# A change to a kernel

A Trainium2 kernel in raw Bass. Each change is traced through the code before it is run; then its result is given, and at the end why.

## The inputs

From the reference program:

~~~python
kernel_name = 'mk_cond_seq_d4_seqx_r2_7553a3'
~~~

The reference program's inputs, by name, type and shape:

~~~text
x: float32 [8, 512, 512]
cond_256: float32 [8, 128]
L0_cond_norm_w: float32 [512, 128]
L0_cond_up_w: float32 [4096, 512]
L0_cond_down_w: float32 [512, 2048]
L1_cond_Wd: float32 [128, 512]
L1_cond_bd: float32 [128]
L1_cond_Wu: float32 [512, 128]
L1_cond_bu: float32 [512]
L1_cond_Wdd: float32 [65536, 128]
L1_cond_bdd: float32 [65536]
L1_cond_Wdu: float32 [65536, 128]
L1_cond_bdu: float32 [65536]
L2_cond_weight: float32 [512]
L2_cond_bias: float32 [512]
L2_cond_lin_w: float32 [512, 128]
L2_cond_lin_b: float32 [512]
L3_cond_attn_gamma_w: float32 [512, 128]
L3_cond_attn_beta_w: float32 [512, 128]
L3_cond_W_q: float32 [512, 512]
L3_cond_W_k: float32 [512, 512]
L3_cond_W_v: float32 [512, 512]
L3_cond_W_o: float32 [512, 512]
L3_cond_attn_alpha_w: float32 [512, 128]
L3_cond_ffn_gamma_w: float32 [512, 128]
L3_cond_ffn_beta_w: float32 [512, 128]
L3_cond_gate_w: float32 [2048, 512]
L3_cond_hidden_w: float32 [2048, 512]
L3_cond_out_w: float32 [512, 2048]
L3_cond_out_b: float32 [512]
L3_cond_ffn_alpha_w: float32 [512, 128]
~~~

## The kernel

This version passes the check below. Parts that the changes do not touch are left out, as marked.

~~~python
from contextlib import ExitStack
import concourse.bass as bass
from concourse import mybir
F32 = mybir.dt.float32
F16 = mybir.dt.float16
BF16 = mybir.dt.bfloat16
ALU = mybir.AluOpType
ACT = mybir.ActivationFunctionType
AX = mybir.AxisListType
P = 128
NB, S, D = 8, 512, 512
C = D // P
FF = 2048
NJ = FF // P
NH, DH = 16, 32
BN = 128
PIECE = 2048
UP_PIECES = 8
# ... lines 19 to 63 left out
def layer0(nc, t, dram):
    with ExitStack() as ctx:
        def sb(name, shape, dt=F32):
            return ctx.enter_context(nc.sbuf_tensor(name, shape, dt))
        def sem(name):
            return ctx.enter_context(nc.semaphore(name))
        up_hi = sb("up_hi", [P, NJ, C, 2 * P], F16)
        up_lo = sb("up_lo", [P, NJ, C, 2 * P], F16)
# ... lines 72 to 77 left out
        h0_hi = sb("h0_hi", [P, C, S], F16)
        h0_lo = sb("h0_lo", [P, C, S], F16)
# ... lines 80 to 89 left out
        hyw_hi = sb("hyw_hi", [P, 2, HALF], F16)
        hyw_lo = sb("hyw_lo", [P, 2, HALF], F16)
        hy_out = sb("hy_out", [P, 2, NB, HY_HALF])
        cond = sb("cond", [P, NB])
        cond_hl = sb("cond_hl", [P, 2 * NB], F16)
        cond_h0 = sb("cond_h0", [P, 2 * NB], F16)
# ... lines 96 to 100 left out
        ps_u = ctx.enter_context(nc.psum_tensor("ps_u", [P, 4, S], F32))
        ps_hy = ctx.enter_context(nc.psum_tensor("ps_hy", [P, 2, S], F32))
        ps_d = ctx.enter_context(nc.psum_tensor("ps_d", [P, S], F32))
        ps_sq = ctx.enter_context(nc.psum_tensor("ps_sq", [P, S], F32))
# ... lines 105 to 160 left out
        with nc.Block() as block:
            @block.sync
            def _(sp):
# ... lines 164 to 166 left out
                for dst, src in ((t["ident"][:], "ident"), (t["pvec"][:], "pvec"), (t["bd"][:], "bd"),
                                 (t["base"][:], "base_w"), (base_b, "base_b")):
                    sp.dma_start(dst, dram[src]).then_inc(const_in, 16)
# ... lines 170 to 243 left out
            def _(pe):
# ... lines 245 to 254 left out
                def hyper(p, k):
# ... lines 256 to 258 left out
                    for m in range(HY_CHUNK):
# ... lines 260 to 263 left out
                        mm = nc.tensor.matmul(out, hyw_lo[:, k % 2, w], cond_h0[:], start=False, stop=True)
                    mm.then_inc(hy_mm, 1)
                def spread(p):
# ... lines 267 to 269 left out
                    for bank, col in ((ps_d, inv_col), (ps_sq, max_col)):
                        for k in range(4):
                            mm = nc.tensor.matmul(bank[:, k * P:(k + 1) * P],
                                                  col[:, k:k + 1].broadcast_to((P, P)), t["ident"][:],
                                                  start=True, stop=True)
                    mm.then_inc(max_spread, 1)
                def down(p, c):
# ... lines 277 to 282 left out
                    for j in range(NJ):
                        mm = nc.tensor.matmul(ps_d[:], down_q[:, j, c * P:(c + 1) * P], q[:, j, :],
                                              start=(j == 0), stop=(j == NJ - 1))
                    mm.then_inc(down_done, 1)
                def turn(b):
                    pe.wait_ge(max_step, MAX_STEPS * b + MAX_STEPS)
                    for k in range(4):
                        mm = nc.tensor.transpose(ps_sq[:, k * P:(k + 1) * P], run_max[:, k * P:(k + 1) * P],
                                                 t["ident"][:])
                    mm.then_inc(max_turned, 1)
                def batch(b, last):
                    first = isinstance(b, int) and b == 0
                    for j in range(NJ):
# ... lines 296 to 301 left out
                        for part in range(2):
                            bank = ps_u[:, 2 * (j % 2) + part, :]
                            for c in range(C):
# ... lines 305 to 310 left out
                                mm = nc.tensor.matmul(bank, lo, h0_hi[:, c, :], start=False, stop=(c == C - 1))
                        mm.then_inc(up_done, 1)
# ... lines 313 to 346 left out
                for j in range(NJ):
                    if j % 4 == 0:
                        pe.wait_ge(q_ready, 4 * (NB - 1) + j // 4 + 1)
                    for c in range(C):
                        mm = nc.tensor.matmul(ps_u[:, c, :], down_q[:, j, c * P:(c + 1) * P], q[:, j, :],
                                              start=(j == 0), stop=(j == NJ - 1))
                        if j == NJ - 1:
                            mm.then_inc(down_done, 1)
            @block.scalar
            def _(act):
# ... lines 357 to 365 left out
                def high_parts(n):
                    if not (isinstance(n, int) and n == 0):
                        act.wait_ge(up_done, NJ * n)
                    for c in range(C):
                        act.wait_ge(hf_done, C * n + (c + 1))
                        nc.scalar.activation(h0_hi[:, c, :], x_next[:, c, :], ACT.Copy).then_inc(hi_done, 1)
# ... lines 372 to 377 left out
                def piece(n):
                    act.wait_ge(ring_in[n % RING], 16 * (n // RING + 1))
                    nc.scalar.activation(up_hi[:, n, :, :].rearrange("p c f -> p (c f)"),
                                         ring[:, n % RING, :], ACT.Copy, scale=UP_SCALE).then_inc(piece_act, 1)
                def hyper_high(p, k):
# ... lines 383 to 385 left out
                    nc.scalar.activation(hyw_hi[:, k % 2, :], ring[:, k % RING, :], ACT.Copy, scale=HW_SCALE)\
# ... lines 387 to 392 left out
                def keep_max(p):
# ... lines 394 to 396 left out
                    nc.scalar.activation(y_max[:], ps_sq[:], ACT.Copy).then_inc(y_max_ready, 1)
                act.wait_ge(consts_set, 5)
                act.wait_ge(condw_in, 32)
                nc.scalar.activation(cond_hl[:, 0:NB], cond[:], ACT.Copy, scale=HC_SCALE).then_inc(cond_split, 1)
                nc.scalar.activation(cond_h0[:, 0:NB], cond[:], ACT.Copy, scale=HC_SCALE).then_inc(cond_split, 1)
                squares(0)
                act.wait_ge(cond_done, 1)
                nc.scalar.activation(t["cn"][:].rearrange("p i c b -> p (i c b)"), ps_hy[:, 0, 0:8 * C * NB],
                                     ACT.Copy).then_inc(cond_out, 1)
# ... lines 406 to 450 left out
            def _(dve):
                def add_squares(n):
# ... lines 453 to 462 left out
                    dve.sem_inc(sumsq_ready, 1)
# ... lines 464 to 472 left out
                def low_parts(n):
                    for c in range(C):
                        dve.wait_ge(hi_done, C * n + (c + 1))
                        nc.vector.tensor_tensor(h0_lo[:, c, :], x_next[:, c, :], h0_hi[:, c, :], ALU.subtract)\
                            .then_inc(h0_ready, 1)
                def piece(n):
                    dve.wait_ge(piece_act, n + 1)
                    nc.vector.scalar_tensor_tensor(out=up_lo[:, n, :, :].rearrange("p c f -> p (c f)"),
                                                   in0=ring[:, n % RING, :], scalar=UP_SCALE,
                                                   in1=up_hi[:, n, :, :].rearrange("p c f -> p (c f)"),
                                                   op0=ALU.mult, op1=ALU.subtract).then_inc(piece_dve, 1)
# ... lines 484 to 503 left out
                def hyper_low(p, k):
                    dve.wait_ge(hyw_hi_done, HY_CHUNKS * p + (k + 1))
                    nc.vector.scalar_tensor_tensor(out=hyw_lo[:, k % 2, :], in0=ring[:, k % RING, :],
                                                   scalar=HW_SCALE, in1=hyw_hi[:, k % 2, :],
                                                   op0=ALU.mult, op1=ALU.subtract).then_inc(hyw_done, 1)
# ... lines 509 to 535 left out
                def quantise(p, g):
# ... lines 537 to 545 left out
                    nc.vector.tensor_scalar(q[:, 4 * g:4 * g + 4, :], part, ROUND, ROUND,
                                            ALU.add, ALU.subtract).then_inc(q_ready, 1)
                def y_chunk(p, c, src):
# ... lines 549 to 554 left out
                    nc.vector.scalar_tensor_tensor(out=y_tmp[:], in0=src, scalar=w_mean127[:],
# ... lines 556 to 559 left out
                nc.vector.scalar_tensor_tensor(out=cond_hl[:, NB:2 * NB], in0=cond[:], scalar=HC_SCALE,
                                               in1=cond_hl[:, 0:NB], op0=ALU.mult, op1=ALU.subtract)\
# ... lines 562 to 647 left out
                    y_chunk(NB - 1, c, ps_u[:, c, :])
def layers123(nc, t, dram):
    with ExitStack() as ctx:
        def sb(name, shape, dt=F32):
            return ctx.enter_context(nc.sbuf_tensor(name, shape, dt))
        def sem(name):
            return ctx.enter_context(nc.semaphore(name))
        w_hi = sb("w_hi", [P, 4, C, D], F16)
        w_lo = sb("w_lo", [P, 4, C, D], F16)
        xa = sb("xa", [P, C, S])
        xr = sb("xr", [P, C, S])
        sq = sb("sq", [P, C, S])
        pair = sb("pair", [P, 2, S])
        total = sb("total", [P, S])
        root_col = sb("root_col", [P, 4])
        invert_col = sb("invert_col", [P, 4])
        mean = sb("mean", [P, P])
        raw = sb("raw", [P, 2 * NB, HY_HALF])
        wb = sb("wb", [P, 2, D])
        dn = sb("dn", [P, S])
        a_hi = sb("a_hi", [P, C, S], F16)
# ... lines 669 to 678 stand in the diff
        o_lo = sb("o_lo", [P, C, S], F16)
        q_max = sb("q_max", [P, 4])
        neg_max = sb("neg_max", [P, 4, 2], F16)
        halves = prob[:].rearrange("p a k s -> p (a k s)").bitcast(F16).rearrange("p (t c s) -> p t c s", t=4, c=C)
        ps_s = ctx.enter_context(nc.psum_tensor("ps_s", [P, 4, S], F32))
        ps_t = ctx.enter_context(nc.psum_tensor("ps_t", [P, 2, S], F32))
        ps_av = ctx.enter_context(nc.psum_tensor("ps_av", [P, S], F32))
        ps_m = ctx.enter_context(nc.psum_tensor("ps_m", [P, S], F32))
        w_in = [sem(f"w_in{i}") for i in range(2)]
        w_hi_done = sem("w_hi_done")
        w_lo_done = sem("w_lo_done")
        presets = sem("presets")
        x1_in = sem("x1_in")
        raw_in = sem("raw_in")
        wb_done = sem("wb_done")
        prep_mm = sem("prep_mm")
        m_free = sem("m_free")
        dn_done = sem("dn_done")
        x2_done = sem("x2_done")
        pair_done = sem("pair_done")
        total_ready = sem("total_ready")
        xc_done = sem("xc_done")
        sq_done = sem("sq_done")
        root_done = sem("root_done")
        inv_done = sem("inv_done")
        x_scaled = sem("x_scaled")
        x3_part = sem("x3_part")
        x3_done = sem("x3_done")
        a_part = sem("a_part")
        a_hi_done = sem("a_hi_done")
        a_done = sem("a_done")
        x3_stored = sem("x3_stored")
        xr_in = sem("xr_in")
        qkv_mm = sem("qkv_mm")
        qkv_hi = sem("qkv_hi")
        qkv_lo = sem("qkv_lo")
        stack_in = sem("stack_in")
        s_ready = sem("s_ready")
        max_half = sem("max_half")
        neg_hi = sem("neg_hi")
        neg_ready = sem("neg_ready")
        row_mm = sem("row_mm")
# ... lines 721 to 730 stand in the diff
        nrm_step = sem("nrm_step")
        nrm_inv = sem("nrm_inv")
        o_hi_done = sem("o_hi_done")
        o_done = sem("o_done")
        out_mm = sem("out_mm")
        x4_done = sem("x4_done")
        x4_stored = sem("x4_stored")
        STACKS = 2 * 4 * 3
        def m_use(b, k, last=False):
            return PREP_STEPS + (NH + PREP_STEPS) * b + PREP_SLOTS[k] + 1 + k
        def m_use_row(b, h, last):
            before = 0 if last else sum(s < h for s in PREP_SLOTS)
            return PREP_STEPS + (NH + PREP_STEPS) * b + h + before
        with nc.Block() as block:
            @block.sync
            def _(sp):
                sp.dma_start(xa[:], dram["y"][0]).then_inc(x1_in, 16)
                sp.dma_start(raw[:], dram["hyper_out"][:, :, :, 0, :].rearrange("a i p m -> p (a i) m"))\
                    .then_inc(raw_in, 16)
                def store_residual(n):
                    sp.wait_ge(a_part, C * n + C)
                    sp.dma_start(dram["x3"][n], xa[:]).then_inc(x3_stored, 16)
                def stack(n):
                    for part, dst, base in ((0, qs, 0), (1, ks, 4)):
                        sp.wait_ge(qkv_lo, 12 * n + base + 4)
                        for r, src in enumerate((0, 1, 0) if part == 0 else (0, 0, 1)):
                            for j in range(4):
                                sp.dma_start(dst[DH * r:DH * r + DH, j:NH:4, :],
                                             halves[DH * j:DH * j + DH, 2 * part + src, :, :])\
                                    .then_inc(stack_in, 16)
                for i in range(4):
                    if i >= 2:
                        sp.wait_ge(w_lo_done, i - 1)
                    sp.dma_start(prob[:, i % 2, :, :], dram["w_attn"][i]).then_inc(w_in[i % 2], 16)
# ... lines 765 to 767 left out
                def batch(b, last):
# ... lines 769 to 771 left out
                    for g in range(4):
                        if g == 3 and not last:
                            store_residual(b + 1)
                        sp.wait_ge(av_copied, NH * b + 4 * g + 4)
                        for i in range(3):
                            for j in range(4):
                                sp.dma_start(nrm[DH * j:DH * j + DH, g % 2, i, :],
                                             av[DH * i:DH * i + DH, g % 2, j, :]).then_inc(nrm_in[g % 2], 16)
                    if not last:
                        stack(b + 1)
                        sp.wait_ge(x3_stored, 16 * b + 32)
                    sp.wait_ge(x4_done, C * b + C)
                    sp.dma_start(dram["x4"][b], xr[:]).then_inc(x4_stored, 16)
                batch(0, False)
                with sp.Fori(1, NB - 1) as b:
                    batch(b, False)
                batch(NB - 1, True)
                sp.wait_ge(x4_stored, 16 * NB)
            @block.gpsimd
            def _(pool):
                nc.gpsimd.memset(mean[:], 1.0 / D).then_inc(presets, 1)
# ... lines 793 to 798 stand in the diff
                        src = xa
                        pool.wait_ge(x2_done, C * n + C)
                    else:
                        src = sq
                        pool.wait_ge(sq_done, 2 * n + k)
                    nc.gpsimd.tensor_tensor(pair[:], src[:, 0:2, :], src[:, 2:4, :], ALU.add).then_inc(pair_done, 1)
                    pool.wait_ge(pair_done, 3 * n + k + 1)
                    nc.gpsimd.tensor_tensor(total[:], pair[:, 0, :], pair[:, 1, :], ALU.add).then_inc(total_ready, 1)
                def normalise(b, g):
                    pool.wait_ge(nrm_in[g % 2], b * (2 * 192) + 192 * (g // 2 + 1))
                    if g >= 1:
                        pool.wait_ge(o_done, C * b + g)
                    n = nrm[:, g % 2, :, :]
                    nc.gpsimd.tensor_tensor(n[:, 0, :], n[:, 0, :], n[:, 1, :], ALU.add).then_inc(nrm_step, 1)
                    pool.wait_ge(nrm_inv, C * b + g + 1)
                    pool.wait_ge(nrm_step, 12 * b + 3 * g + 1)
                    nc.gpsimd.tensor_tensor(n[:, 0, :], n[:, 0, :], n[:, 2, :], ALU.mult).then_inc(nrm_step, 1)
                add_chunks(0, 0)
                add_chunks(0, 1)
                add_chunks(0, 2)
# ... lines 819 to 832 stand in the diff
                        if i in NORM_SLOTS:
                            normalise(b, NORM_SLOTS.index(i))
                    normalise(b, 3)
                batch(0, False)
                with pool.Fori(1, NB - 1) as b:
                    batch(b, False)
                batch(NB - 1, True)
            @block.tensor
            def _(pe):
                def prep(n, k, use):
                    pe.wait_ge(m_free, use)
                    if k == 0:
                        pe.wait_ge(x1_in, n * 16 + 16)
                        pe.wait_ge(wb_done, n + 1)
                        for c in range(C):
                            mm = nc.tensor.matmul(ps_m[:], wb[:, 0, c * P:(c + 1) * P], xa[:, c, :],
                                                  start=(c == 0), stop=(c == C - 1))
                    elif k <= C:
                        pe.wait_ge(dn_done, n + 1)
                        mm = nc.tensor.matmul(ps_m[:], wb[:, 1, (k - 1) * P:k * P], dn[:], start=True, stop=True)
                    elif k == MEAN_STEP:
                        pe.wait_ge(total_ready, 3 * n + 1)
                        mm = nc.tensor.matmul(ps_m[:], mean[:], total[:], start=True, stop=True)
                    elif (k - MEAN_STEP) % 2 == 1:
                        pe.wait_ge(total_ready, 3 * n + 2 + (k - MEAN_STEP) // 2)
                        for i in range(4):
                            mm = nc.tensor.matmul(ps_m[:, i:i + 1], total[:, i * P:(i + 1) * P], mean[:, 0:1],
                                                  start=True, stop=True)
                    else:
                        pe.wait_ge(inv_done, 2 * n + (k - MEAN_STEP) // 2)
                        for i in range(4):
                            mm = nc.tensor.matmul(ps_m[:, i * P:(i + 1) * P],
                                                  invert_col[:, i:i + 1].broadcast_to((P, P)), t["ident"][:],
                                                  start=True, stop=True)
                    mm.then_inc(prep_mm, 1)
                def three_parts(out, pairs):
                    for i, (l_hi, l_lo, r_hi, r_lo) in enumerate(pairs):
# ... lines 870 to 872 left out
                        mm = nc.tensor.matmul(out, l_lo, r_hi, start=False, stop=end)
                    return mm
                def project(n):
                    pe.wait_ge(a_done, n + 1)
                    for m in range(12):
                        i, g = m // 4, m % 4
                        if m >= 4:
                            pe.wait_ge(qkv_lo, 12 * n + m - 3)
# ... lines 881 to 889 left out
                        three_parts(ps_s[:, g, :], pairs).then_inc(qkv_mm, 1)
                def project_out(b, last):
                    pe.wait_ge(o_done, C * b + C)
                    for g in range(C):
                        if last:
                            pe.wait_ge(max_half, 2 * NH * NB)
                        else:
                            pe.wait_ge(qkv_lo, 12 * b + 12 + 9 + g)
                        cols = slice(g * P, (g + 1) * P)
                        three_parts(ps_s[:, g, :], [(w_hi[:, 3, c, cols], w_lo[:, 3, c, cols], o_hi[:, c, :],
                                                     o_lo[:, c, :]) for c in range(C)]).then_inc(out_mm, 1)
                def attend(b, last):
                    pe.wait_ge(stack_in, (16 * STACKS) * b + 16 * STACKS)
                    pe.wait_ge(qkv_lo, 12 * b + 12)
                    if not (isinstance(b, int) and b == 0):
                        pe.wait_ge(x4_done, C * b)
                    for i in range(NH + 3):
                        if i < NH:
                            for f in range(2):
                                if i >= 1:
                                    pe.wait_ge(max_half, (2 * NH) * b + 2 * i - 1 + f)
                                for qb in (2 * f, 2 * f + 1):
                                    mm = nc.tensor.matmul(ps_s[:, qb, :], qs[0:3 * DH, i, qb * P:(qb + 1) * P],
                                                          ks[0:3 * DH, i, :], start=True, stop=True)
                                mm.then_inc(s_ready, 1)
                        if i - 1 in PREP_SLOTS and not last:
                            k = PREP_SLOTS.index(i - 1)
                            prep(b + 1, k, m_use(b, k))
                        for f in range(2):
                            if 1 <= i <= NH:
                                h = i - 1
                                if f == 0:
                                    pe.wait_ge(row_ready, NH * b + h + 1)
                                for kb in (2 * f, 2 * f + 1):
                                    if not (isinstance(b, int) and (b * NH + h) * 4 + kb < 2):
                                        pe.wait_ge(exp_done, (4 * NH) * b + 4 * h + kb - 1)
# ... lines 926 to 946 stand in the diff
                            for qb in range(4):
# ... lines 948 to 954 stand in the diff
                project(0)
                def batch(b, last):
                    attend(b, last)
                    if not last:
                        project(b + 1)
                    project_out(b, last)
                batch(0, False)
                with pe.Fori(1, NB - 1) as b:
                    batch(b, False)
                batch(NB - 1, True)
            @block.scalar
            def _(act):
                def relu(n):
                    act.wait_ge(prep_mm, PREP_STEPS * n + 1)
                    nc.scalar.activation(dn[:], ps_m[:], ACT.Relu, bias=t["bd"][:]).then_inc(dn_done, 1)
                    act.wait_ge(dn_done, n + 1)
                    act.sem_inc(m_free, 1)
                def squares(n, k):
                    if k == 0:
                        act.wait_ge(xc_done, n + 1)
                    else:
                        act.wait_ge(x3_done, n + 1)
                    nc.scalar.activation(sq[:], xa[:], ACT.Square).then_inc(sq_done, 1)
                def root(n, k):
                    act.wait_ge(prep_mm, PREP_STEPS * n + MEAN_STEP + 2 + 2 * k)
                    nc.scalar.activation(root_col[:], ps_m[:, 0:4], ACT.Sqrt, bias=t["eps5" if k == 0 else "eps6"][:])\
                        .then_inc(root_done, 1)
                    act.wait_ge(root_done, 2 * n + k + 1)
                    act.sem_inc(m_free, 1)
                def a_high(n):
                    act.wait_ge(a_part, C * n + C)
# ... lines 986 to 1000 stand in the diff
                    nc.scalar.activation(o_hi[:, g, :], nrm[:, g % 2, 0, :], ACT.Copy).then_inc(o_hi_done, 1)
                def weights_high(i):
                    act.wait_ge(w_in[i % 2], 16 * (i // 2 + 1))
                    nc.scalar.activation(w_hi[:, i, :, :], prob[:, i % 2, :, :], ACT.Copy, scale=W_SCALE)\
                        .then_inc(w_hi_done, 1)
                relu(0)
                weights_high(0)
                squares(0, 0)
                weights_high(1)
                root(0, 0)
                weights_high(2)
                squares(0, 1)
                weights_high(3)
                root(0, 1)
                a_high(0)
                act.wait_ge(w_lo_done, 4)
                project(0)
                def batch(b, last):
                    if not last:
                        act.wait_ge(x3_stored, 16 * b + 16)
                        act.dma_start(xa[:], dram["y"][b + 1]).then_inc(x1_in, 16)
                        act.wait_ge(wb_done, b + 1)
                        act.dma_start(raw[:], dram["hyper_out"][:, :, :, b + 1, :].rearrange("a i p m -> p (a i) m"))\
                            .then_inc(raw_in, 16)
                    for i in range(NH + 3):
                        if not last:
                            if i - 1 in SQUARE_SLOTS:
                                squares(b + 1, SQUARE_SLOTS.index(i - 1))
                            if i == HIGH_SLOT:
                                a_high(b + 1)
                        if 1 <= i <= NH:
# ... lines 1032 to 1040 stand in the diff
                            h = i - 3
                            act.wait_ge(av_mm, NH * b + h + 1)
                            if h % 4 == 0 and not (isinstance(b, int) and b * NH + h < 8):
                                act.wait_ge(nrm_step, 12 * b + (3 * (h // 4) - 3))
                            nc.scalar.activation(av[:, (h // 4) % 2, h % 4, :], ps_av[0:3 * DH, :], ACT.Copy)\
                                .then_inc(av_copied, 1)
                        if not last:
                            if i - 1 == PREP_SLOTS[0]:
                                relu(b + 1)
                            if i - 1 in PREP_SLOTS[MEAN_STEP + 1::2]:
                                root(b + 1, (PREP_SLOTS.index(i - 1) - MEAN_STEP) // 2)
                        if i < NH:
                            act.wait_ge(row_mm, NH * b + i + 1)
                            nc.scalar.activation(qs[3 * DH:3 * DH + 2, i, :], ps_m[0:2, :], ACT.Copy)\
                                .then_inc(row_ready, 1)
                            act.wait_ge(row_ready, NH * b + i + 1)
                            act.sem_inc(m_free, 1)
                        if 1 <= i <= NH:
                            h = i - 1
# ... lines 1060 to 1067 stand in the diff
                        project(b + 1)
                    o_high(b, 3)
                batch(0, False)
                with act.Fori(1, NB - 1) as b:
                    batch(b, False)
                batch(NB - 1, True)
            @block.vector
            def _(dve):
                def adapter_weights(n):
                    dve.wait_ge(raw_in, n * 16 + 16)
                    if not (isinstance(n, int) and n == 0):
                        dve.wait_ge(prep_mm, PREP_STEPS * (n - 1) + MEAN_STEP)
                    nc.vector.scalar_tensor_tensor(out=wb[:].rearrange("p a d -> p (a d)"),
                                                   in0=raw[:].rearrange("p a m -> p (a m)"),
                                                   scalar=0.1 / (HW_SCALE * HC_SCALE),
                                                   in1=t["base"][:].rearrange("p a d -> p (a d)"),
                                                   op0=ALU.mult, op1=ALU.add).then_inc(wb_done, 1)
                def adapter_out(n, c):
                    dve.wait_ge(prep_mm, PREP_STEPS * n + c + 2)
                    nc.vector.scalar_tensor_tensor(out=xa[:, c, :], in0=ps_m[:], scalar=t["pvec"][:, PV_BU, c:c + 1],
                                                   in1=xa[:, c, :], op0=ALU.add, op1=ALU.add).then_inc(x2_done, 1)
                    dve.wait_ge(x2_done, C * n + c + 1)
                    dve.sem_inc(m_free, 1)
                def centre(n):
# ... lines 1092 to 1096 left out
                    dve.sem_inc(m_free, 1)
# ... lines 1098 to 1102 left out
                def scale_by_inverse(n, k):
                    dve.wait_ge(prep_mm, PREP_STEPS * n + MEAN_STEP + 3 + 2 * k)
                    dst = xa if k == 0 else sq
                    nc.vector.tensor_tensor(dst[:], xa[:], ps_m[:].unsqueeze(1).broadcast_to((P, C, S)), ALU.mult)\
                        .then_inc(x_scaled, 1)
                    dve.wait_ge(x_scaled, 2 * n + k + 1)
                    dve.sem_inc(m_free, 1)
                def condition(n, k):
                    dst = xa if k == 0 else sq
                    for c in range(C):
                        if k == 0:
                            scale, bias = t["w2"][:, c:c + 1], t["tar"][:, c, bass.ds(n, 1)]
                        else:
                            scale, bias = t["cn"][:, CN_AG, c, bass.ds(n, 1)], t["cn"][:, CN_AB, c, bass.ds(n, 1)]
                        nc.vector.tensor_scalar(dst[:, c, :], dst[:, c, :], scale, bias, ALU.mult, ALU.add)\
                            .then_inc(x3_part if k == 0 else a_part, 1)
                    if k == 0:
                        dve.wait_ge(x3_part, C * n + C)
                        dve.sem_inc(x3_done, 1)
                def a_low(n):
                    dve.wait_ge(a_hi_done, n + 1)
# ... lines 1124 to 1130 stand in the diff
                        else:
                            dst, hi = vs[:, m % 4, :, DH:2 * DH], vs[:, m % 4, :, 0:DH]
                            src = src.rearrange("p (h d) -> p h d", d=DH)
                        nc.vector.scalar_tensor_tensor(out=dst, in0=src, scalar=1.0 / W_SCALE, in1=hi,
                                                       op0=ALU.mult, op1=ALU.subtract).then_inc(qkv_lo, 1)
                def norm_inverse(b, g):
                    dve.wait_ge(nrm_in[g % 2], b * (2 * 192) + 192 * (g // 2 + 1))
                    nc.vector.reciprocal(nrm[:, g % 2, 2, :], nrm[:, g % 2, 2, :])\
                        .then_inc(nrm_inv, 1)
                def o_low(b, g):
                    dve.wait_ge(o_hi_done, C * b + g + 1)
                    nc.vector.tensor_tensor(o_lo[:, g, :], nrm[:, g % 2, 0, :], o_hi[:, g, :], ALU.subtract)\
                        .then_inc(nrm_step, 1)
                    dve.wait_ge(nrm_step, 12 * b + 3 * g + 3)
                    dve.sem_inc(o_done, 1)
                adapter_weights(0)
                def weights_low(i):
                    dve.wait_ge(w_hi_done, i + 1)
                    nc.vector.scalar_tensor_tensor(out=w_lo[:, i, :, :], in0=prob[:, i % 2, :, :], scalar=W_SCALE,
                                                   in1=w_hi[:, i, :, :], op0=ALU.mult, op1=ALU.subtract)\
                        .then_inc(w_lo_done, 1)
# ... lines 1152 to 1166 left out
                def batch(b, last):
                    for i in range(NH + 2):
                        if i < NH:
                            for f in range(2):
                                dve.wait_ge(s_ready, (2 * NH) * b + 2 * i + f + 1)
                                if f == 0 and not (isinstance(b, int) and b * NH + i < 1):
                                    dve.wait_ge(neg_ready, NH * b + i)
                                nc.vector.tensor_reduce(q_max[:, 2 * f:2 * f + 2], ps_s[:, 2 * f:2 * f + 2, :],
                                                        AX.X, ALU.max).then_inc(max_half, 1)
                            dve.wait_ge(max_half, (2 * NH) * b + 2 * i + 2)
                            if not (isinstance(b, int) and b * NH + i < 1):
                                dve.wait_ge(row_mm, NH * b + i)
                            nc.vector.tensor_scalar(neg_max[:, :, 0], q_max[:], -1.0 / MAX_SCALE, None, ALU.mult)\
                                .then_inc(neg_hi, 1)
                            dve.wait_ge(neg_hi, NH * b + i + 1)
                            nc.vector.scalar_tensor_tensor(out=neg_max[:, :, 1], in0=q_max[:],
                                                           scalar=-1.0 / MAX_SCALE, in1=neg_max[:, :, 0],
                                                           op0=ALU.mult, op1=ALU.subtract).then_inc(neg_ready, 1)
                        if not last:
                            if i - 1 in PREP_SLOTS[1:5]:
                                adapter_out(b + 1, PREP_SLOTS.index(i - 1) - 1)
                            if i - 1 == PREP_SLOTS[5]:
                                centre(b + 1)
                            if i - 1 in PREP_SLOTS[MEAN_STEP + 1::2]:
# ... lines 1191 to 1205 stand in the diff
                            if i - 1 in SCALE_SLOTS:
                                condition(b + 1, SCALE_SLOTS.index(i - 1))
                            if i - 1 == HIGH_SLOT:
                                a_low(b + 1)
                        if i in NORM_SLOTS:
                            norm_inverse(b, NORM_SLOTS.index(i))
                        if i - 1 in NORM_SLOTS:
                            o_low(b, NORM_SLOTS.index(i - 1))
                    norm_inverse(b, 3)
                    if not last:
                        project(b + 1)
                    o_low(b, 3)
                    dve.wait_ge(xr_in, b * 16 + 16)
                    for c in range(C):
                        dve.wait_ge(out_mm, C * b + c + 1)
                        nc.vector.scalar_tensor_tensor(out=xr[:, c, :], in0=ps_s[:, c, :],
                                                       scalar=t["cn"][:, CN_AA, c, bass.ds(b, 1)],
                                                       in1=xr[:, c, :], op0=ALU.mult, op1=ALU.add)\
                            .then_inc(x4_done, 1)
                batch(0, False)
                with dve.Fori(1, NB - 1) as b:
                    batch(b, False)
                batch(NB - 1, True)
def layer3_ffn(nc, t, dram):
    with ExitStack() as ctx:
        def sb(name, shape, dt=F32):
            return ctx.enter_context(nc.sbuf_tensor(name, shape, dt))
        def sem(name):
            return ctx.enter_context(nc.semaphore(name))
        gh_hi = sb("gh_hi", [P, NJ, C, 2 * P], F16)
        gh_lo = sb("gh_lo", [P, NJ, C, 2 * P], F16)
        out_hi = sb("out_hi", [P, NJ, D], F16)
        out_lo = sb("out_lo", [P, NJ, D], F16)
# ... lines 1239 to 1241 left out
        f_hi = sb("f_hi", [P, C, S], F16)
        f_lo = sb("f_lo", [P, C, S], F16)
# ... lines 1244 to 1248 left out
        g_hi = sb("g_hi", [P, NJ, S], F16)
        g_lo = sb("g_lo", [P, NJ, S], F16)
        ps_u = ctx.enter_context(nc.psum_tensor("ps_u_c", [P, 4, S], F32))
        ps_o = ctx.enter_context(nc.psum_tensor("ps_o", [P, 2, S], F32))
        ps_sq = ctx.enter_context(nc.psum_tensor("ps_sq_c", [P, S], F32))
# ... lines 1254 to 1277 left out
        with nc.Block() as block:
            @block.sync
            def _(sp):
                sp.dma_start(x_next[:], dram["x4"][0]).then_inc(x_next_in, 16)
                for n in range(FFN_PIECES):
                    if n >= FFN_RING:
                        sp.wait_ge(piece_lo, n - FFN_RING + 1)
                    src = dram["gate_hidden"][n] if n < UP_PIECES else dram["out_w"][n - UP_PIECES]
                    sp.dma_start(ring[:, n % FFN_RING, :], src).then_inc(ring_in[n % FFN_RING], 16)
# ... lines 1287 to 1301 left out
            def _(pe):
# ... lines 1303 to 1307 left out
                def batch(b, last):
                    pe.wait_ge(f_ready, C * b + C)
                    for j in range(NJ):
# ... lines 1311 to 1314 left out
                        for part in range(2):
                            bank = ps_u[:, 2 * (j % 2) + part, :]
                            for c in range(C):
# ... lines 1318 to 1321 left out
                                mm = nc.tensor.matmul(bank, lo, f_hi[:, c, :], start=False, stop=(c == C - 1))
                        mm.then_inc(pair_done, 1)
                    if not last:
                        sum_squares(b + 1)
                    for c in range(C):
# ... lines 1327 to 1330 left out
                        for j in range(NJ):
# ... lines 1332 to 1338 left out
                            mm = nc.tensor.matmul(ps_o[:, c % 2, :], lo, g_hi[:, j, :], start=False,
                                                  stop=(j == NJ - 1))
                        mm.then_inc(out_done, 1)
# ... lines 1342 to 1346 left out
            def _(act):
# ... lines 1348 to 1355 left out
                def high_parts(n):
                    for c in range(C):
                        act.wait_ge(f_done, C * n + c + 1)
                        nc.scalar.activation(f_hi[:, c, :], tmp[:, c % 2, :], ACT.Copy).then_inc(f_hi_done, 1)
# ... lines 1360 to 1363 left out
                def piece(n):
                    act.wait_ge(ring_in[n % FFN_RING], 16 * (n // FFN_RING + 1))
                    dst = (gh_hi[:, 2 * n:2 * n + 2, :, :].rearrange("p j c f -> p (j c f)") if n < UP_PIECES else
                           out_hi[:, 4 * (n - UP_PIECES):4 * (n - UP_PIECES) + 4, :].rearrange("p j d -> p (j d)"))
                    nc.scalar.activation(dst, ring[:, n % FFN_RING, :], ACT.Copy, scale=W_SCALE)\
# ... lines 1369 to 1374 left out
                def batch(b, last):
                    for j in range(NJ + 1):
# ... lines 1377 to 1382 left out
                        if j >= 1:
# ... lines 1384 to 1386 left out
                            nc.scalar.activation(g_hi[:, j - 1, :], g[:, (j - 1) % 2, :], ACT.Copy)\
# ... lines 1388 to 1400 left out
            def _(dve):
                def add_squares(n):
# ... lines 1403 to 1410 left out
                    dve.sem_inc(sumsq_ready, 1)
                def normalise(n):
# ... lines 1413 to 1415 left out
                    for c in range(C + 1):
# ... lines 1417 to 1425 left out
                        if c >= 1:
                            dve.wait_ge(f_hi_done, C * n + c)
                            nc.vector.tensor_tensor(f_lo[:, c - 1, :], tmp[:, (c - 1) % 2, :],
                                                    f_hi[:, c - 1, :], ALU.subtract).then_inc(f_ready, 1)
                def piece(n):
# ... lines 1431 to 1435 left out
                    nc.vector.scalar_tensor_tensor(out=part(gh_lo, out_lo), in0=ring[:, n % FFN_RING, :],
                                                   scalar=W_SCALE, in1=part(gh_hi, out_hi),
                                                   op0=ALU.mult, op1=ALU.subtract).then_inc(piece_lo, 1)
# ... lines 1439 to 1442 left out
                def batch(b, last):
                    for j in range(NJ + 1):
# ... lines 1445 to 1451 left out
                        if j >= 1:
                            dve.wait_ge(g_hi_done, NJ * b + j)
                            nc.vector.tensor_tensor(g_lo[:, j - 1, :], g[:, (j - 1) % 2, :], g_hi[:, j - 1, :],
                                                    ALU.subtract).then_inc(g_ready, 1)
# ... lines 1456 to 1477 left out
def program(nc, ins, out):
    dram = dict(zip(INPUTS, ins))
    dram["out"] = out
    dram["y"] = nc.dram_tensor("y", [NB, P, C, S], F32, kind="Internal").ap()
    dram["x3"] = nc.dram_tensor("x3", [NB, P, C, S], F32, kind="Internal").ap()
    dram["x4"] = nc.dram_tensor("x4", [NB, P, C, S], F32, kind="Internal").ap()
    dram["hyper_out"] = nc.dram_tensor("hyper_out", [NB, 2, P, NB, HY_HALF], F32, kind="Internal").ap()
    with ExitStack() as ctx:
        t = {}
        for name, shape in (("ident", [P, P]), ("ones", [P, P]), ("eps6", [P, 1]), ("eps5", [P, 1]),
                            ("pvec", [P, 5, C]), ("bd", [P, 1]), ("base", [P, 2, D]), ("ident16", [P, P]),
                            ("cn", [P, 8, C, NB]), ("tar", [P, C, NB]), ("w2", [P, C]), ("outb", [P, C, NB])):
            t[name] = ctx.enter_context(nc.sbuf_tensor(name, shape, F16 if name == "ident16" else F32))
# ... lines 1491 to 1542 left out
~~~

## The check

Each version is built for the chip and then run in the instruction-level simulator with its race detector on. The run must end, and the outputs must be finite and agree with the reference within bounds. A version can fail by a data race, a semaphore race, a deadlock, NaN or inf, wrong values, a read of memory that it has not written, or a refusal by the build. The simulator fills memory that was never written with NaN and refuses most reads of bytes that still belong to an earlier tile. The race detector takes semaphore waits and drains, with what follows from them, as order. Queue order serves between TensorE's matmuls and transposes, except in the row-tile case below; on another engine it does not order a compute instruction's write after an earlier compute instruction's read, whatever the distance. It also counts as data races, when nothing orders them, two engines on one PSUM bank and 32-partition quadrant, reads included; two matmuls from different row tiles of one tiling mode into one bank and quadrant; and two Pool instructions in which different Q7 cores both read or both write the same 16 partitions, the cores being counted from each operand's start partition. A wait on an engine's compute instruction covers its earlier compute instructions. Most reads of SBUF or PSUM bytes last written under another tensor's name are refused, padding included.

## Change 1, to the kernel above

~~~diff
--- before.py
+++ after.py
@@ -669,10 +669,11 @@
         a_lo = sb("a_lo", [P, C, S], F16)
         qs = sb("qs", [P, NH, S], F16)
         ks = sb("ks", [P, NH, S], F16)
-        vs = sb("vs", [P, 4, NH, 3 * DH], F16)
+        vs = sb("vs", [P, 2, NH, 3 * DH], F16)
+        vf = sb("vf", [P, 2, NH, 3 * DH])
         prob = sb("prob", [P, 2, 4, S])
-        p_hi = sb("p_hi", [P, 2, 4, S], F16)
-        p_lo = sb("p_lo", [P, 2, 4, S], F16)
+        p_hi = sb("p_hi", [P, 2, 2, S], F16)
+        p_lo = sb("p_lo", [P, 2, 2, S], F16)
         av = sb("av", [3 * DH, 2, 4, S])
         nrm = sb("nrm", [P, 2, 3, S])
         o_hi = sb("o_hi", [P, C, S], F16)
@@ -721,10 +722,9 @@
         row_ready = sem("row_ready")
         t_ready = sem("t_ready")
         exp_done = sem("exp_done")
-        p_hi_act = sem("p_hi_act")
-        p_hi_dve = sem("p_hi_dve")
-        p_lo_pool = sem("p_lo_pool")
-        p_lo_dve = sem("p_lo_dve")
+        p_hi_done = sem("p_hi_done")
+        p_lo_done = sem("p_lo_done")
+        av_half = sem("av_half")
         av_mm = sem("av_mm")
         av_copied = sem("av_copied")
         nrm_in = [sem(f"nrm_in{i}") for i in range(2)]
@@ -793,6 +793,10 @@
                 pool.wait_ge(presets, 1)
                 nc.gpsimd.memset(vs[:, :, :, 2 * DH:3 * DH], 1.0).then_inc(presets, 1)
                 pool.wait_ge(presets, 2)
+                nc.gpsimd.memset(vf[:, :, :, DH:2 * DH], 0.0).then_inc(presets, 1)
+                pool.wait_ge(presets, 3)
+                nc.gpsimd.memset(vf[:, :, :, 2 * DH:3 * DH], 1.0).then_inc(presets, 1)
+                pool.wait_ge(presets, 4)
                 nc.gpsimd.memset(ks[3 * DH:P, :, :], MAX_SCALE).then_inc(presets, 1)
                 def add_chunks(n, k):
                     if k == 0:
@@ -819,14 +823,11 @@
                 def batch(b, last):
                     for i in range(2, NH + 2):
                         h = i - 2
-                        pool.wait_ge(p_hi_act, NH * b + h + 1)
+                        pool.wait_ge(p_hi_done, NH * b + (h + 1))
                         if not (isinstance(b, int) and b * NH + h < 2):
-                            pool.wait_ge(av_mm, NH * b + h - 1)
-                        nc.gpsimd.tensor_tensor(p_lo[:, h % 2, 0:2, :], prob[:, h % 2, 0:2, :],
-                                                p_hi[:, h % 2, 0:2, :], ALU.subtract).then_inc(p_lo_pool, 1)
-                        pool.wait_ge(p_hi_dve, NH * b + h + 1)
-                        nc.gpsimd.tensor_tensor(p_lo[:, h % 2, 2, :], prob[:, h % 2, 2, :],
-                                                p_hi[:, h % 2, 2, :], ALU.subtract).then_inc(p_lo_pool, 1)
+                            pool.wait_ge(av_mm, NH * b + (h - 1))
+                        nc.gpsimd.tensor_tensor(p_lo[:, h % 2, :, :], prob[:, h % 2, 0:2, :],
+                                                p_hi[:, h % 2, :, :], ALU.subtract).then_inc(p_lo_done, 1)
                         if not last:
                             if i in SUM_SLOTS:
                                 add_chunks(b + 1, SUM_SLOTS.index(i))
@@ -926,21 +927,24 @@
                                     nc.tensor.matmul(ps_t[:, kb % 2, :], ks[0:3 * DH + 2, h, kb * P:(kb + 1) * P],
                                                      qs[0:3 * DH + 2, h, :], start=True, stop=True)\
                                         .then_inc(t_ready, 1)
-                            if i >= 3:
+                            if i >= 3 and f == 0:
                                 h = i - 3
-                                if f == 0:
-                                    pe.wait_ge(p_lo_pool, (2 * NH) * b + 2 * h + 2)
-                                    pe.wait_ge(p_lo_dve, NH * b + h + 1)
-                                    if not (isinstance(b, int) and b * NH + h < 1):
-                                        pe.wait_ge(av_copied, NH * b + h)
-                                for kb in (2 * f, 2 * f + 1):
+                                if not (isinstance(b, int) and b * NH + h < 1):
+                                    pe.wait_ge(av_copied, NH * b + h)
+                                for kb in (2, 3):
+                                    mm = nc.tensor.matmul(ps_av[0:3 * DH, :], vf[:, kb - 2, h, :],
+                                                          prob[:, h % 2, kb, :], start=(kb == 2), stop=False)
+                                mm.then_inc(av_half, 1)
+                            if i >= 3 and f == 1:
+                                h = i - 3
+                                pe.wait_ge(p_lo_done, NH * b + (h + 1))
+                                for kb in (0, 1):
                                     v = vs[:, kb, h, :]
                                     nc.tensor.matmul(ps_av[0:3 * DH, :], v, p_hi[:, h % 2, kb, :],
-                                                     start=(kb == 0), stop=False)
+                                                     start=False, stop=False)
                                     mm = nc.tensor.matmul(ps_av[0:3 * DH, :], v, p_lo[:, h % 2, kb, :],
-                                                          start=False, stop=(kb == 3))
-                                if f == 1:
-                                    mm.then_inc(av_mm, 1)
+                                                          start=False, stop=(kb == 1))
+                                mm.then_inc(av_mm, 1)
                         if i < NH:
                             pe.wait_ge(neg_ready, NH * b + i + 1)
                             pe.wait_ge(m_free, m_use_row(b, i, last))
@@ -948,7 +952,7 @@
                                 mm = nc.tensor.matmul(ps_m[0:2, qb * P:(qb + 1) * P], neg_max[:, qb, :],
                                                       t["ident16"][:], start=True, stop=True)
                             mm.then_inc(row_mm, 1)
-                pe.wait_ge(presets, 3)
+                pe.wait_ge(presets, 5)
                 for k in range(PREP_STEPS):
                     prep(0, k, k)
                 pe.wait_ge(w_lo_done, 4)
@@ -986,15 +990,15 @@
                     nc.scalar.activation(a_hi[:], sq[:], ACT.Copy).then_inc(a_hi_done, 1)
                 def project(n):
                     if not (isinstance(n, int) and n == 0):
-                        act.wait_ge(p_lo_pool, (2 * NH) * n)
-                        act.wait_ge(p_lo_dve, NH * n)
+                        act.wait_ge(av_mm, NH * n)
                     for m in range(12):
                         act.wait_ge(qkv_mm, 12 * n + m + 1)
                         if m < 8:
                             dst, src = halves[:, 2 * (m // 4), m % 4, :], ps_s[:, m % 4, :]
                         else:
-                            dst = vs[:, m % 4, :, 0:DH]
-                            src = ps_s[:, m % 4, :].rearrange("p (h d) -> p h d", d=DH)
+                            kb = m - 8
+                            dst = vs[:, kb, :, 0:DH] if kb < 2 else vf[:, kb - 2, :, 0:DH]
+                            src = ps_s[:, kb, :].rearrange("p (h d) -> p h d", d=DH)
                         nc.scalar.activation(dst, src, ACT.Copy, scale=1.0 / W_SCALE).then_inc(qkv_hi, 1)
                 def o_high(b, g):
                     act.wait_ge(nrm_step, 12 * b + 3 * g + 2)
@@ -1032,9 +1036,8 @@
                             h = i - 1
                             for kb in range(4):
                                 act.wait_ge(t_ready, (4 * NH) * b + 4 * h + kb + 1)
-                                if kb == 0 and not (isinstance(b, int) and b * NH + h < 2):
-                                    act.wait_ge(p_lo_pool, (2 * NH) * b + 2 * h - 2)
-                                    act.wait_ge(p_lo_dve, NH * b + h - 1)
+                                if kb % 2 == 0 and not (isinstance(b, int) and b * NH + h < 2):
+                                    act.wait_ge(p_lo_done if kb == 0 else av_half, NH * b + (h - 1))
                                 nc.scalar.activation(prob[:, h % 2, kb, :], ps_t[:, kb % 2, :], ACT.Exp,
                                                      scale=SCORE_SCALE).then_inc(exp_done, 1)
                         if i >= 3:
@@ -1060,8 +1063,8 @@
                             act.wait_ge(exp_done, (4 * NH) * b + 4 * h + 2)
                             if not (isinstance(b, int) and b * NH + h < 2):
                                 act.wait_ge(av_mm, NH * b + h - 1)
-                            nc.scalar.activation(p_hi[:, h % 2, 0:2, :], prob[:, h % 2, 0:2, :], ACT.Copy)\
-                                .then_inc(p_hi_act, 1)
+                            nc.scalar.activation(p_hi[:, h % 2, :, :], prob[:, h % 2, 0:2, :], ACT.Copy)\
+                                .then_inc(p_hi_done, 1)
                         if i - 1 in NORM_SLOTS:
                             o_high(b, NORM_SLOTS.index(i - 1))
                     if not last:
@@ -1124,7 +1127,10 @@
                     nc.vector.tensor_tensor(a_lo[:], sq[:], a_hi[:], ALU.subtract).then_inc(a_done, 1)
                 def project(n):
                     for m in range(12):
-                        dve.wait_ge(qkv_hi, 12 * n + m + 1)
+                        dve.wait_ge(qkv_hi, 12 * n + (m + 1))
+                        if m >= 10:
+                            dve.sem_inc(qkv_lo, 1)
+                            continue
                         src = ps_s[:, m % 4, :]
                         if m < 8:
                             dst, hi = halves[:, 2 * (m // 4) + 1, m % 4, :], halves[:, 2 * (m // 4), m % 4, :]
@@ -1191,15 +1197,6 @@
                                 inverse(b + 1, (PREP_SLOTS.index(i - 1) - MEAN_STEP) // 2)
                             if i - 1 in SCALE_SLOTS:
                                 scale_by_inverse(b + 1, SCALE_SLOTS.index(i - 1))
-                        if i >= 2:
-                            h = i - 2
-                            if not (isinstance(b, int) and b * NH + h < 2):
-                                dve.wait_ge(av_mm, NH * b + h - 1)
-                            dve.wait_ge(exp_done, (4 * NH) * b + 4 * h + 4)
-                            nc.vector.tensor_copy(p_hi[:, h % 2, 2:4, :], prob[:, h % 2, 2:4, :]).then_inc(p_hi_dve, 1)
-                            dve.wait_ge(p_hi_dve, NH * b + h + 1)
-                            nc.vector.tensor_tensor(p_lo[:, h % 2, 3, :], prob[:, h % 2, 3, :], p_hi[:, h % 2, 3, :],
-                                                    ALU.subtract).then_inc(p_lo_dve, 1)
                         if not last:
                             if i == 0:
                                 adapter_weights(b + 1)
~~~

### Trace

1. Hunks in order.
   - Buffers: `vs` shrinks to two key blocks, F32 `vf` [P,2,NH,96] is new, and `p_hi`/`p_lo` shrink to two blocks.
   - Semaphores: four p_hi/p_lo semaphores go; `p_hi_done`, `p_lo_done`, `av_half` come.
   - Pool: two `vf` memsets, with `presets` to 5; one subtract per head.
   - TensorE: blocks 2,3 use `vf` x `prob` in F32 at f==0; blocks 0,1 use `vs` x `p_hi`/`p_lo` at f==1. `presets` wait 3 becomes 5.
   - ScalarE: `project` waits on `av_mm`; V blocks 2,3 go to `vf`; the exp waits are split between `p_lo_done` and `av_half`; p_hi is renamed.
   - VectorE: `project` does a bare `dve.sem_inc(qkv_lo, 1)` for m = 10, 11; the p_hi/p_lo block is removed.

2. Space per partition: `vs` falls 12288 to 6144 bytes, `vf` adds 12288, and `p_hi` and `p_lo` fall 8192 to 4096 each. The net is -2048 bytes. Semaphores fall by one.

3. Who fills `vf`? Columns 32:64 get 0.0 and 64:96 get 1.0 from Pool. Columns 0:32 come from ScalarE at m = 10, 11 (`kb - 2` = 0, 1). Presets count: mean 1, `vs` 2, `vf` 3 and 4, `ks` 5. `pe.wait_ge(presets, 5)` is the total. Rows of the result are V, zero and the sum, which added to `vs` rows hi, lo, sum keep the meaning of `nrm`.

4. Is the mixed group sound? The stationary operand is F32 [128,96], the moving one F32 [128,512], the output one bank. kb=2 has start=True, kb=3 and the four F16 matmuls have start=False, and the last (kb=1, p_lo) stops. Between halves only `ps_t` gets matmuls, another bank. The Trainium skill's PSUM page says a first matmul clears the bits of its own bank and quadrants only, so the sum of `ps_av` survives.

5. Does TensorE read `prob[:, h%2, 2:4]` after exp? At i=3, h=0, the preceding t matmul kb=1 waited for exp_done 4*2+0=8, above 4. At i=10, h=7, that wait is 36, above 32. At i=17, h=14, the last wait was 62, above 60. At i=18, h=15, 64 is needed and no exp wait stands. `av_copied` >= 15 is waited on; ScalarE makes that copy at i=17, after all exps of i=16, so it covers them.

6. Is `prob` overwritten too soon? Head h, kb=0 waits `p_lo_done` >= h-1, so Pool finished head h-2, and Pool itself waited on `p_hi_done`, covering ScalarE's read. kb=2 waits `av_half` >= h-1, so head h-2's F32 matmuls are done. For b=1, h=0 the values are 15, which is head 14 of batch 0, the same slot. This closes.

7. Can `av_half` deadlock? ScalarE at i=h+1 wants the half from TensorE at the same i, f==0. Before it TensorE needs exp_done at most 4h, all earlier exps, and `av_copied` >= h-2, from the previous ScalarE iteration. It then issues kb 2,3, whose waits 4h+1 and 4h+2 are met by exps 0 and 1, which stand before the `av_half` wait. `p_lo_done` for h-2 needs `p_hi_done` from ScalarE iteration h-1. No cycle.

8. Batch edge: the halves of Q and K live in `prob`. ScalarE's `act.wait_ge(av_mm, NH * n)` covers TensorE's last reads of `prob`, `vs` and `vf`, and through `p_lo_done` Pool's reads. VectorE writes its parts only after `qkv_hi`, which follows. The removed VectorE waits on `av_mm` and `exp_done` guarded only `p_hi`/`p_lo`. TensorE's reuse of `ps_s` after the last reduce is ordered by `neg_ready` of head 15.

9. VectorE `project` now has two kinds of increment on `qkv_lo`. m = 0..9 use `.then_inc(qkv_lo, 1)` on a `scalar_tensor_tensor`; m = 10, 11 use `dve.sem_inc(qkv_lo, 1)` after only `dve.wait_ge(qkv_hi, 12 * n + (m + 1))`. Is the bare increment ordered behind m=9's completion? The Trainium skill's PSUM page says sequencer-only semaphore operations wait for earlier instructions to be dispatched, not completed. Elsewhere in the printed code a `sem_inc` follows a wait on the preceding instruction, as in `dve.wait_ge(x_scaled, ...)` then `dve.sem_inc(m_free, 1)`. Here no such wait exists.

10. Does `qkv_hi` >= 11 imply it indirectly? ScalarE m=10 waits for `qkv_mm` 11. TensorE m=10 waits for `qkv_lo` >= 10-3 = 7, so VectorE m=6 is done. Nothing in that chain waits on m = 7, 8, 9. So with n=0: count 7, those three dispatched but unfinished, `qkv_hi` = 11, and the bare increment may make 8.

11. Who waits on such a value? TensorE m=11: `pe.wait_ge(qkv_lo, 12 * n + m - 3)`, which is 8, meant for m=7 to release bank 3. SP's `stack` for K also waits on base+4 = 8, meant for m=7's low half in `prob`. Either can be met by m=7's increment or by the m=10 increment. `attend` waits on the full 12, which needs every increment.

12. `project_out` waits 9, 10, 11, 12 of the next batch. Could m=9 still read bank 1 there? It first waits `o_done` C*b+C, and VectorE's `o_low(b, 3)` comes after `project(b + 1)` and is waited on through `nrm_step` before that increment. This covers m = 8, 9. That place closes; for `last` the wait is on `max_half`.

13. Weighing: space, initialization, slots, accumulation and deadlock all close. One ordering stays open: the bare increments on `qkv_lo` beside unfinished instruction increments on the same semaphore, met already in `project(0)`. A data race on bank 3 would be its consequence, but the ambiguity of the wait comes first. What keeps this short of certain is whether the detector takes a bare increment as following its engine's earlier completions; in practice timing would usually land in order. The forecast is a semaphore race, with a pass as the real alternative.

Verdict before the run: it fails with a semaphore race (chance of passing: 42 in 100).

### Result

The version failed with a semaphore race.

~~~text
SemaphoreRace: DVE (I-9828) increments semaphore 180:qkv_lo from 10 to 11 and is not ordered after SP (I-5281)'s wait for it >= 8, which can be met by DVE (I-9822) (incremented it to 8) and also by this update: on hardware the wait may pass after either.
~~~

## Trying a fix

Step 9 found it. In `project(0)`, I-9822 is the m = 7 increment to 8 that meets SP's `stack` wait; I-9828 is the bare m = 10 increment from 10 to 11, held back by neither that wait nor counts 1 to 8.

~~~diff
--- before.py
+++ after.py
@@ -1130,4 +1130,5 @@
                         dve.wait_ge(qkv_hi, 12 * n + (m + 1))
                         if m >= 10:
+                            dve.wait_ge(qkv_lo, 12 * n + m)
                             dve.sem_inc(qkv_lo, 1)
                             continue
~~~

At m = 10 the new wait needs 12n + 10, so the bare increment follows every counted completion; at m = 11 it needs 12n + 11, which the previous bare increment supplies. All increments waited for stand earlier on VectorE, so no deadlock arises, and totals stay 12 per batch. Space is unchanged. The same order serves TensorE's waits. What remains is a second fault behind this one, in the mixed F32 and F16 group or the split `prob` waits, which recount as closed. Chance of passing: 86 in 100.

The patched version passed the check.

The run confirms that the wait on `qkv_lo` closes the race and that no second fault showed; the patched version was not run on a chip. This cures the fault and keeps the change. It gives up letting the bare increments run beside m = 7 to 9. The cause's "nor counts 1 to 8" is too wide: TensorE's wait for 7 already orders counts 1 to 7, and 8 was missing. The m = 11 wait was not tested alone.

## Why change 1 failed

The deciding rule is on the Trainium skill's PSUM page: a sequencer's semaphore operation follows dispatch, not completion. Before the change, m = 10 and 11 incremented through `.then_inc` on VectorE instructions, so their counts came with completion, behind the earlier ones. On a chip the early increment could let SP copy K's low half before m = 7 wrote it, or TensorE reuse bank 3 (not run).

The trace in hindsight. The forecast was right. Steps 9 to 11 decided it, and they hold: the chain guarantees only 7, and SP's K stack wait for 8 is the one in the message. The result settles step 13's doubt: the detector does not take a bare increment as following its engine's earlier completions. Step 10's example of 7 to 8 and the message's 10 to 11 are the same missing order. The trace named bank 3 reuse as a consequence; the patched version's added wait closes that too.

To carry over. When a bare `sem_inc` raises a semaphore that instructions of the same engine also raise, look for the waiters on lower counts. For each one, check that the bare increment is ordered after that wait or after the increments that the wait counts. A wait by the engine on its own earlier increments, as in this patch, is one way to get the second.
